# A change to a kernel

A Trainium2 kernel in raw Bass. Each change is traced through the code before it is run; then its result is given, and at the end why.

## The kernel

This version passes the check below. Parts that the changes do not touch are left out, as marked.

~~~python
import concourse.bass as bass
from concourse import mybir
from contextlib import ExitStack
F32 = mybir.dt.float32
I32 = mybir.dt.int32
ALU = mybir.AluOpType
ACT = mybir.ActivationFunctionType
AX = mybir.AxisListType
P = 128
B = 8
T = 512
D = 512
E = 1024
N = 16
R = 64
TT = T // P
DT = D // P
ET = E // P
EPS = 1e-5
NEG = -1.0e30
SP_CAP = 40.0
NW, NB, BQ, BK, FS, FH, N2W, N2B = range(8)
# ... lines 23 to 29 stand in the diff
        for engine in set(self.by):
            self.per[engine] = self.by.count(engine)
        self.n = len(self.by)
    def full(self, b, name, k=0):
        return (b + 1) * self.n + self.first[name] + k + 1
    def drained(self, b, name, k=0):
        at = self.first[name] + k
        engine = self.by[at]
        return engine, (b + 1) * self.per[engine] + self.by[: at + 1].count(engine)
    def before(self, b, name, k, ring):
        at = self.first[name] + k - ring
        if at >= 0:
            engine = self.by[at]
# ... lines 43 to 48 stand in the diff
    def take(self, name):
        self.held.append(self.nc.alloc_semaphore(name=name))
# ... lines 51 to 55 left out
def prologue(nc, sems, d, mod_all, banks):
    with ExitStack() as ctx:
        sb = lambda n, s, t=F32: ctx.enter_context(nc.sbuf_tensor("pro_" + n, s, t))
# ... lines 59 to 73 left out
        full, drained, mod_step, ada_ready = sem("full"), sem("drained"), sem("mod_step"), sem("ada_ready")
# ... lines 75 to 77 left out
        with nc.Block() as block:
# ... lines 79 to 151 left out
            def _(dve):
# ... lines 153 to 187 left out
                for s in range(2):
                    for m in range(8):
# ... lines 190 to 193 left out
                        dve.tensor_copy(fused[i % 2][:, :], banks[3 + i % 2][:, :]).then_inc(fused_ready, 1)
                dve.wait_ge(fused_full, 18)
                dve.tensor_tensor(mod_all["bzc"][:, :], banks[5][:, 0:16], mod_all["ssm_cols"][:, BC:BC + 16], ALU.add)
def attention_layer(nc, sems, d, mod_all, banks, layer, x_in, x_out):
    H = (16, 8, 16)[layer]
# ... lines 199 to 211 stand in the diff
    UNITS = TT * H
    with ExitStack() as ctx:
        sb = lambda n, s, t=F32: ctx.enter_context(nc.sbuf_tensor(pre + n, s, t))
# ... lines 215 to 217 left out
        rows = sb("rows", [P, 3, D])
# ... lines 219 to 221 left out
        keep_in = sb("keep_in", [P, B * TT], I32 if layer == 0 else F32)
        keep = sb("keep", [P, B * TT])
# ... lines 224 to 235 stand in the diff
        y_stats = sb("y_stats", [P, TT, 6])
        y_mv = sb("y_mv", [P, TT, 2])
        y_rstd = sb("y_rstd", [P, TT])
        k_max = sb("k_max", [P, DT])
        k_sum = sb("k_sum", [P, DT])
        q_max = sb("q_max", [P, TT, H])
        q_sum = sb("q_sum", [P, TT, H])
# ... lines 243 to 253 stand in the diff
        x_loaded = [sem(f"x_loaded{j}") for j in range(2)]
        mask_loaded = [sem(f"mask_loaded{j}") for j in range(2)]
        x_stored = [sem(f"x_stored{j}") for j in range(2)]
        psum_full = sem("psum_full")
        drained = {"act": sem("act_drained"), "dve": sem("dve_drained")}
        mask_ready, stats_ready, mv_ready = sem("mask_ready"), sem("stats_ready"), sem("mv_ready")
        var_ready, rstd_ready, xn_ready, xb_ready = sem("var_ready"), sem("rstd_ready"), sem("xn_ready"), sem("xb_ready")
        k_max_ready, k_exp_ready, rk_ready = sem("k_max_ready"), sem("k_exp_ready"), sem("rk_ready")
        k_norm_ready = sem("k_norm_ready")
        q_max_ready, q_sub_ready, q_exp_ready = sem("q_max_ready"), sem("q_sub_ready"), sem("q_exp_ready")
        q_sum_ready, v_ready, out_ready = sem("q_sum_ready"), sem("v_ready"), sem("out_ready")
# ... lines 265 to 267 left out
        pt_full, pt_ready, pv_done, y_drained = sem("pt_full"), sem("pt_ready"), sem("pv_done"), sem("y_drained")
        def wait_bank(pe, b, name, k):
# ... lines 270 to 288 stand in the diff
        def transposes(pe, b, name, src):
            for k in range(4):
                wait_bank(pe, b, name, k)
                for i in range(4):
                    last = pe.transpose(bank_of(name, k)[:, i * P:(i + 1) * P], src[:, i, k * P:(k + 1) * P],
                                        ident[:, :])
                last.then_inc(psum_full, 1)
        def project_t(pe, b, name, weight):
            for m in range(DT):
                wait_bank(pe, b, name, m)
                for k in range(DT):
                    last = pe.matmul(bank_of(name, m)[:, :], weight[:, k, m * P:(m + 1) * P], xn_t[:, k, :],
                                     start=(k == 0), stop=(k == DT - 1))
                last.then_inc(psum_full, 1)
        def project(pe, b, name, src_t, weight):
            for t in range(TT):
                wait_bank(pe, b, name, t)
                for k in range(DT):
                    last = pe.matmul(bank_of(name, t)[:, :], src_t[:, k, t * P:(t + 1) * P], weight[:, k, :],
# ... lines 308 to 314 stand in the diff
                    if g > 0:
                        pe.wait_ge(s_drained, b * UNITS + g * HG + i - HG + 1)
                    head = slice(dh * i, dh * (i + 1))
# ... lines 318 to 399 left out
        with nc.Block() as block:
            @block.sync
            def _(sp):
# ... lines 403 to 408 left out
                sp.dma_start(rows[:, :, :].rearrange("p r n -> p (r n)"),
                             d["att_rows"][layer:layer + 1, :].broadcast_to([P, 3 * D])).then_inc(w_loaded, 16)
                sp.dma_start(ident[:, :], d["ident"]).then_inc(w_loaded, 16)
                sp.dma_start(block_mask[:, :], d["block_masks"][:, 1 if dh == 64 else 0, :]).then_inc(w_loaded, 16)
                sp.dma_start(keep_in[:, :], d[f"mask{layer}_t"]).then_inc(w_loaded, 16)
                def load(b, j):
# ... lines 415 to 449 stand in the diff
            def _(pool):
# ... lines 451 to 521 stand in the diff
                            wait_bank(pe, b, "A", g)
# ... lines 523 to 553 stand in the diff
                    dve.tensor_scalar(keep[:, :], keep_in[:, :], 1.0, None, ALU.not_equal).then_inc(const_ready, 1)
# ... lines 555 to 557 left out
                col = lambda v, k: cols[:, v * DT + k:v * DT + k + 1]
                def norm_stats(b, src, out, agg, stats_sem, agg_sem):
                    for t in range(TT):
                        dve.bn_stats(out[:, t, :], src[:, t, :]).then_inc(stats_sem, 1)
                    for t in range(TT):
# ... lines 563 to 569 stand in the diff
                                          ).then_inc(mask_ready, 1)
# ... lines 571 to 603 stand in the diff
                        dve.wait_ge(rk_ready, b + 1)
# ... lines 605 to 608 left out
                    for t in range(TT):
                        dve.wait_ge(psum_full, st.full(b, "V", t))
                        dve.tensor_tensor(v_tm[:, t, :], bank_of("V", t)[:, :], rows[:, 1, :], ALU.add
                                          ).then_inc(drained["dve"], 1)
                        dve.wait_ge(*wait_drained(b, "V", t))
                        dve.tensor_scalar(v_tm[:, t, :], v_tm[:, t, :], keep[:, bass.ds(b * TT + t, 1)], None, ALU.mult
                                          ).then_inc(v_ready, 1)
# ... lines 616 to 623 stand in the diff
                            dve.wait_ge(psum_full, st.full(b, "A", g))
                            if layer == 0:
                                ins = dve.tensor_tensor(attn[:, g, :], bank_of("A", g)[:, 0:P], block_mask[:, :],
                                                        ALU.mult)
                            else:
                                ins = dve.scalar_tensor_tensor(attn[:, g, :], bank_of("A", g)[:, 0:P],
                                                               k_sum[:, g:g + 1], block_mask[:, :], ALU.mult, ALU.mult)
                            ins.then_inc(drained["dve"], 1)
                        dve.wait_ge(q_sum_ready, 2 * b + 2)
                        for t in range(TT):
                            dve.wait_ge(psum_full, st.full(b, "Y", t))
                            dve.tensor_tensor(y[:, t, :].rearrange("p (h e) -> p h e", e=dh),
                                              bank_of("Y", t)[:, :].rearrange("p (h e) -> p h e", e=dh),
                                              q_sum[:, t, :].unsqueeze(2).broadcast_to([P, H, dh]), ALU.mult
# ... lines 638 to 656 stand in the diff
    plan = []
    for p in range(PARTS):
        plan += [(f"Z1{p}", 2, "act"), (f"O{p}", 1, "dve")]
# ... lines 660 to 662 left out
    st = Stages(plan)
    RING = 2
    def bank_of(name, k):
        return banks[6 if name[:2] == "Z1" else 7 if name[0] == "O" else 6 + (st.first[name] + k) % RING]
    GE = 4
    UNITS = 4
    STEPS = UNITS * N
# ... lines 670 to 673 left out
    with ExitStack() as ctx:
        sb = lambda n, s, t=F32: ctx.enter_context(nc.sbuf_tensor("ssm_" + n, s, t))
# ... lines 676 to 689 left out
        skip, xs, xn = work[:, 0], work[:, 1], work[:, 2]
        x = sb("x", [P, TT, D])
        xn_t = sb("xn_t", [P, DT, T])
# ... lines 693 to 709 left out
        w_loaded, const_ready, passed = sem("w_loaded"), sem("const_ready"), sem("passed")
        half_ready, w_out_loaded = sem("half_ready"), sem("w_out_loaded")
        x_loaded, x_stored, ada_loaded, gate_loaded = sem("x_loaded"), sem("x_stored"), sem("ada_loaded"), sem("gate_loaded")
        resid_stored, resid_loaded = sem("resid_stored"), sem("resid_loaded")
        ring_loaded = [sem(f"ring_loaded{i}") for i in range(2)]
        full = sem("full")
        drained = {"act": sem("act_drained"), "dve": sem("dve_drained")}
        stats_ready, mv_ready, var_ready, rstd_ready = sem("stats_ready"), sem("mv_ready"), sem("var_ready"), sem("rstd_ready")
        stats2_ready, mv2_ready, var2_ready, rstd2_ready = sem("stats2_ready"), sem("mv2_ready"), sem("var2_ready"), sem("rstd2_ready")
        xn_ready, xs_ready, xn2_ready, resid_ready = sem("xn_ready"), sem("xs_ready"), sem("xn2_ready"), sem("resid_ready")
# ... lines 720 to 724 left out
        silu_ready, gated, out_ready = sem("silu_ready"), sem("gated"), sem("out_ready")
        def wait_drained(b, name, k):
            engine, count = st.drained(b, name, k)
            return drained[engine], count
        def ring_count(b, name, i):
            return (b * 12 + (BUILT[name] * 4 + 4) + i + 1) * 16
        def batches(eng, before, body, after):
            before()
            body(0, True, False)
            with eng.Fori(1, B - 1) as b:
# ... lines 735 to 755 stand in the diff
                sp.dma_start(ident[:, :], d["ident"]).then_inc(w_loaded, 16)
# ... lines 757 to 759 left out
                sp.dma_start(bf_row[:, :], d["bf_row"].broadcast_to([P, D])).then_inc(w_loaded, 16)
# ... lines 761 to 836 left out
                def norms(b):
                    rsqrt(b, mv, rstd, mv_ready, var_ready, rstd_ready)
                    rsqrt(b, mv2, rstd2, mv2_ready, var2_ready, rstd2_ready)
                    rows = lambda row: row.unsqueeze(1).broadcast_to([P, TT, D])
                    pool.tensor_tensor(skip, xs, rows(bf_row[:, :]), ALU.add).then_inc(resid_ready, 1)
                    pool.wait_ge(resid_ready, b * 3 + 1)
                    pool.tensor_tensor(skip, skip, rows(ada[:, 2, :]), ALU.mult).then_inc(resid_ready, 1)
                    pool.wait_ge(resid_ready, b * 3 + 2)
                    pool.wait_ge(xn_ready, (b + 1) * TT)
                    pool.tensor_tensor(x[:, :, :], skip, x[:, :, :], ALU.add).then_inc(resid_ready, 1)
# ... lines 847 to 864 left out
                def body(b, first, last):
                    pool.wait_ge(resid_ready, (b + 1) * 3)
                    pool.wait_ge(full, st.full(b - 1, "T", DT - 1))
                    direction(b, 0)
                    if not last:
                        pool.wait_ge(x_loaded, (b + 2) * 16)
                        norms(b + 1)
                        pool.wait_ge(resid_ready, (b + 2) * 3)
                        pool.wait_ge(full, st.full(b, "T", DT - 1))
                    direction(b, 1)
# ... lines 875 to 878 left out
            def _(act):
# ... lines 880 to 885 left out
                def drain(b, name, k, out, func, bank=None, **kw):
                    act.wait_ge(full, st.full(b, name, k))
                    act.activation(out, bank_of(name, k if bank is None else bank)[:, :], func, **kw
                                   ).then_inc(drained["act"], 1)
# ... lines 890 to 898 left out
                    out = tile({"Z0": z[0], "Z1": z[1], "MX": mx}[name])
# ... lines 900 to 908 left out
                def norms(b):
                    for k in range(DT):
                        drain(b, "T", k, xn_t[:, k, :], ACT.Identity, scale=cols[:, G2 + k:G2 + k + 1],
                              bias=cols[:, B2 + k:B2 + k + 1])
# ... lines 913 to 946 left out
                def deltas(b, sums):
                    sums()
                    if not isinstance(b, int) or b >= 0:
                        act.wait_ge(gated, (b + 1) * ET)
                    act.wait_ge(*wait_drained(b, "Z0", ET - 1))
                    softplus((b + 1) * 2, direct=True)
                def before():
                    for j in range(2):
                        load_ring("Z0", j, j)
                    around_front(act, drained["act"], "act", lambda: norms(-1),
                                 lambda: [drain_tile(-1, "Z0", m, m % 2, "Z1") for m in range(ET)], deltas)
                def body(b, first, last):
                    act.wait_ge(dbu_ready, SPARE + b * STEPS)
                    unit(b, 0, 0, "Z1", "MX")
                    act.wait_ge(full, st.full(b, "Y00", 0))
                    unit(b, 0, 1, "MX", None if last else "Z0")
                    act.wait_ge(*wait_drained(b, "MX", ET - 1))
                    for m in range(ET):
# ... lines 965 to 977 stand in the diff
                        deltas(b, lambda: None)
                act.preload_act_table_set("natural_log_exp_and_others")
                batches(act, before, body, lambda: None)
            @block.tensor
            def _(pe):
                pe.sem_inc(turned, 1)
# ... lines 984 to 993 left out
                def norms(b):
                    pe.wait_ge(xn2_ready, (b + 2) * TT)
                    for k in range(DT):
                        wait_bank(b, "T", k)
                        for t in range(TT):
                            last = pe.transpose(bank_of("T", k)[:, t * P:(t + 1) * P], xn[:, t, k * P:(k + 1) * P], ident[:, :])
                        last.then_inc(full, 1)
# ... lines 1001 to 1024 left out
                def unit(b, s, g, name, first=False):
# ... lines 1026 to 1041 left out
                    if name == "Z1":
                        pe.wait_ge(*wait_drained(b - 1, "DL0", ET - 1))
                        for p in range(PARTS):
                            for j in range(2):
                                if 2 * p + j > 0:
                                    pe.wait_ge(*wait_drained(b, f"Z1{p if j else p - 1}", 1 - j))
# ... lines 1048 to 1054 stand in the diff
                            wait_bank(b, name, k)
                        pe.sem_inc(passed, 1)
                        base = st.drained(b, name, 0)[1]
# ... lines 1058 to 1075 left out
                        tile(-1, "Z0", m // 2, m % 2)
                def deltas(b, sums):
                    pe.wait_ge(*wait_drained(b, "Z0", ET - 1))
                    dbc(b, 0)
                    sums()
                    dbc_turned(b, 0)
                    dl(b, 0)
# ... lines 1083 to 1085 left out
                def body(b, first, last):
                    unit(b, 0, 0, "Z1", first)
                    sums(b, 0, 0)
                    unit(b, 0, 1, "MX")
                    pe.wait_ge(*wait_drained(b, f"Z1{PARTS - 1}", 1))
                    dbc(b, 1)
# ... lines 1092 to 1098 stand in the diff
                    dl(b, 1)
                    if not last:
                        pe.wait_ge(*wait_drained(b, "T", DT - 1))
                        pe.sem_inc(passed, 1)
                    unit(b, 1, 0, None)
                    sums(b, 1, 0)
# ... lines 1105 to 1120 stand in the diff
                batches(pe, before, body, after)
            @block.vector
            def _(dve):
                dve.sem_inc(added, TT)
                dve.sem_inc(scanned, SCANNED)
# ... lines 1126 to 1200 left out
                def unit(b, s, g, first=False):
# ... lines 1202 to 1226 left out
                    if (s, g) == (0, 0):
                        for n in range(2, N, 2):
                            scan(base + n, 0)
                            add(base + n - 1, n - 1)
                            scan(base + n + 1, 1)
# ... lines 1232 to 1238 stand in the diff
                            n = pair * 2
                            scan(base + n, 0)
                            add(base + n - 1, n - 1)
                            scan(base + n + 1, 1)
                            add(base + n, n)
                    add(base + N - 1, N - 1)
# ... lines 1245 to 1251 stand in the diff
                        dve.tensor_tensor(y_sum[:, g * GE + e, :], bank_of(f"Y{s}{g}", e)[:, :],
                                          y_sum[:, g * GE + e, :], ALU.add).then_inc(drained["dve"], 1)
                def gating(b, g):
                    dve.wait_ge(*wait_drained(b, f"Y1{g}", GE - 1))
                    for m in range(g * GE, (g + 1) * GE):
                        dve.wait_ge(silu_ready, b * ET + m + 1)
                        dve.tensor_tensor(mx[:, m, :], y_sum[:, m, :], mx[:, m, :], ALU.mult).then_inc(gated, 1)
                def deltas(b, sums):
                    dbc(b, 0, None if isinstance(b, int) and b < 0 else b * 32 + 32)
                    sums()
                    dbc_turned(b, 0)
                    softplus(b, 0, (b + 1) * 2)
                    dve.wait_ge(*wait_drained(b, "TC0", 0))
# ... lines 1265 to 1269 left out
                def body(b, first, last):
# ... lines 1271 to 1289 left out
                    unit(b, 1, 0)
                    sums(b, 1, 0)
# ... lines 1292 to 1300 stand in the diff
                    for t in range(TT):
                        output(B, t)
                batches(dve, before, body, after)
def program(nc, d, out):
    with ExitStack() as ctx:
        banks = [ctx.enter_context(nc.psum_tensor(f"bank{i}", [P, 512], F32)) for i in range(8)]
        sb = lambda n, s: ctx.enter_context(nc.sbuf_tensor(n, s, F32))
# ... lines 1308 to 1336 left out
    col = lambda a: a.reshape(-1, P).T
# ... lines 1338 to 1386 left out
~~~

## The check

Each version is built for the chip and then run in the instruction-level simulator with its race detector on. The run must end, and the outputs must be finite and agree with the reference within bounds. A version can fail by a data race, a semaphore race, a deadlock, NaN or inf, wrong values, a read of memory that it has not written, or a refusal by the build. The simulator fills memory that was never written with NaN and refuses most reads of bytes that still belong to an earlier tile.

## Change 1, to the kernel above

~~~diff
--- before.py
+++ after.py
@@ -23,7 +23,7 @@
 G2, B2, BX, BC, BZ, BDT, DPC = 0, 4, 8, 16, 32, 40, 56
 class Stages:
     def __init__(self, plan):
-        self.first, self.by, self.per = {}, [], {}
+        self.plan, self.first, self.by, self.per = plan, {}, [], {}
         for name, n, engine in plan:
             self.first[name] = len(self.by)
             self.by += [engine] * n
@@ -43,6 +43,16 @@
             return engine, (b + 1) * self.per[engine] + self.by[: at + 1].count(engine)
         engine = self.by[at + self.n]
         return engine, b * self.per[engine] + self.by[: at + self.n + 1].count(engine)
+def absent(stages, eng, semaphore, by, b, first, n=1):
+    plan = stages.plan
+    at = [i[0] for i in plan].index(first)
+    count = lambda part: sum(k for _, k, engine in part if by in ("pe", engine))
+    if not count(plan[at:at + n]):
+        return
+    before = (b + 1) * count(plan) + count(plan[:at])
+    if not isinstance(before, int) or before > 0:
+        eng.wait_ge(semaphore, before)
+    eng.sem_inc(semaphore, count(plan[at:at + n]))
 class LayerSemaphores:
     def __init__(self, nc):
         self.nc, self.held = nc, []
@@ -199,13 +209,16 @@
     dh = D // H
     linear = layer < 2
     if linear:
-        plan = [("T", 4, "act"), ("K", 4, "dve"), ("Q", 4, "dve"), ("V", 4, "dve"), ("TK", 4, "act"),
-                ("A", 4, "dve"), ("TQ", 4, "act"), ("Y", 4, "dve"), ("TY", 4, "act"), ("O", 4, "dve")]
+        plan = [("V", 4, "dve"), ("TK", 4, "act"), ("TQ", 4, "act"), ("A", 4, "dve"), ("Y", 4, "dve"),
+                ("T", 4, "act"), ("K", 4, "dve"), ("TY", 4, "act"), ("Q", 4, "dve"), ("O", 4, "dve")]
     else:
-        plan = [("T", 4, "act"), ("K", 4, "act"), ("Q", 4, "act"), ("V", 4, "dve"),
-                ("YT", 4, "dve"), ("TY", 4, "act"), ("O", 4, "dve")]
+        plan = [("V", 4, "dve"), ("YT", 4, "dve"), ("T", 4, "act"), ("K", 4, "act"),
+                ("TY", 4, "act"), ("Q", 4, "act"), ("O", 4, "dve")]
     st = Stages(plan)
-    bank_of = lambda name, k: banks[(st.first[name] + k) % 8]
+    def bank_of(name, k):
+        if linear:
+            return banks[(st.first[name] + k) % 8]
+        return banks[(4 if name in ("V", "YT", "K", "Q") else 0) + k]
     pre = f"l{layer}_"
     HG = 4
     NG = H // HG
@@ -224,12 +237,12 @@
         mask_in = [sb(f"mask_in{j}", [P, T], I32 if layer == 0 else F32) for j in range(2)]
         mask_add = sb("mask_add", [P, T])
         x = [sb(f"x{j}", [P, TT, D]) for j in range(2)]
+        out = [sb(f"out{j}", [P, TT, D]) for j in range(2)]
         xn = sb("xn", [P, TT, D])
         xn_t = sb("xn_t", [P, DT, T])
         k_t = sb("k_t", [P, DT, T])
         v_tm = sb("v_tm", [P, TT, D])
         q_t = sb("q_t", [P, DT, T])
-        attn = sb("attn", [P, DT, P])
         stats = sb("stats", [P, TT, 6])
         mv = sb("mv", [P, TT, 2])
         rstd = sb("rstd", [P, TT])
@@ -243,11 +256,12 @@
         if linear:
             k_tm, q_tm, y = (sb(n, [P, TT, D]) for n in ("k_tm", "q_tm", "y"))
             h_t = sb("h_t", [P, DT, T])
+            attn = sb("attn", [P, DT, P])
         else:
             prob = sb("prob", [P, 2 * HG, T])
             prob_t = sb("prob_t", [P, 2, HG, TT, T])
             y_t = sb("y_t", [P, DT, T])
-            y, h_t = xn, xn_t
+            y, h_t = prob[:, 0:TT, :], prob[:, TT:2 * TT, :]
             s_max = sb("s_max", [P, TT * H])
         w_loaded, const_ready, passed = sem("w_loaded"), sem("const_ready"), sem("passed")
         half_ready = sem("half_ready")
@@ -270,19 +284,16 @@
             if linear:
                 engine, count = st.before(b, name, k, 8)
                 pe.wait_ge(drained[engine], count)
-            elif name == "T":
-                engine, count = st.drained(b - 1, "O", k)
-                pe.wait_ge(drained[engine], count)
-            elif name == "K":
-                engine, count = st.drained(b - 1, "TY", k)
-                pe.wait_ge(drained[engine], count)
-            elif name in ("Q", "V", "O"):
-                engine, count = st.drained(b, {"Q": "T", "V": "K", "O": "YT"}[name], k)
-                pe.wait_ge(drained[engine], count)
+            elif name in ("K", "TY", "Q", "O"):
+                pe.wait_ge(*wait_drained(b, {"K": "YT", "TY": "T", "Q": "K", "O": "TY"}[name], k))
+            elif name == "V":
+                pe.wait_ge(*wait_drained(b - 1, "Q", k))
         def batches(eng, body):
-            with eng.Fori(0, B // 2) as pair:
+            with eng.Fori(0, B // 2 - 1) as pair:
                 for j in range(2):
-                    body(pair * 2 + j, pair, j)
+                    body(pair * 2 + j, pair, j, False)
+            body(B - 2, B // 2 - 1, 0, False)
+            body(B - 1, B // 2 - 1, 1, True)
         def wait_drained(b, name, k):
             engine, count = st.drained(b, name, k)
             return drained[engine], count
@@ -308,7 +319,8 @@
                                      start=(k == 0), stop=(k == DT - 1))
                 last.then_inc(psum_full, 1)
         def attention_pe(pe, b):
-            pe.wait_ge(*wait_drained(b, "Q", DT - 1))
+            pe.wait_ge(*wait_drained(b - 1, "Q", DT - 1))
+            pe.wait_ge(*wait_drained(b - 1, "O", TT - 1))
             def scores(g):
                 quad, t = g // TT, g % TT
                 for i in range(HG):
@@ -415,35 +427,23 @@
                     sp.dma_start(x[j][:, :, :], x_in[b].rearrange("(t p) n -> p t n", p=P)).then_inc(x_loaded[j], 16)
                     sp.dma_start(mask_in[j][:, :], d[f"mask{layer}"][b].broadcast_to([P, T])).then_inc(mask_loaded[j], 16)
                 load(0, 0)
+                load(1, 1)
+                def body(b, pair, j, more):
+                    if more:
+                        sp.wait_ge(xb_ready, b + 1)
+                        sp.sem_inc(passed, 1)
+                        sp.wait_ge(mask_ready, b + 2)
+                        sp.sem_inc(passed, 1)
+                        load(b + 2, j)
+                    sp.wait_ge(out_ready, (b + 1) * TT)
+                    sp.sem_inc(passed, 1)
+                    sp.dma_start(x_out[b].rearrange("(t p) n -> p t n", p=P), out[j][:, :, :]
+                                 ).then_inc(x_stored[j], 16)
                 with sp.Fori(0, B // 2 - 1) as pair:
                     for j in range(2):
-                        b = pair * 2 + j
-                        if j == 0:
-                            sp.wait_ge(x_stored[1], pair * 16 + 16)
-                            sp.sem_inc(passed, 1)
-                            sp.wait_ge(mask_ready, b + 1)
-                            sp.sem_inc(passed, 1)
-                            load(b + 1, 1)
-                        sp.wait_ge(out_ready, (b + 1) * TT)
-                        sp.sem_inc(passed, 1)
-                        sp.dma_start(x_out[b].rearrange("(t p) n -> p t n", p=P), x[j][:, :, :]
-                                     ).then_inc(x_stored[j], 16)
-                        if j == 0:
-                            sp.wait_ge(x_stored[0], pair * 16 + 32)
-                            sp.sem_inc(passed, 1)
-                            sp.wait_ge(mask_ready, b + 2)
-                            sp.sem_inc(passed, 1)
-                            load(b + 2, 0)
-                b = B - 2
-                sp.wait_ge(x_stored[1], B // 2 * 16)
-                sp.wait_ge(mask_ready, b + 1)
-                sp.sem_inc(passed, 1)
-                load(b + 1, 1)
+                        body(pair * 2 + j, pair, j, True)
                 for j in range(2):
-                    sp.wait_ge(out_ready, (b + j + 1) * TT)
-                    sp.sem_inc(passed, 1)
-                    sp.dma_start(x_out[b + j].rearrange("(t p) n -> p t n", p=P), x[j][:, :, :]
-                                 ).then_inc(x_stored[j], 16)
+                    body(B - 2 + j, B // 2 - 1, j, False)
                 for j in range(2):
                     sp.wait_ge(x_stored[j], B // 2 * 16 + 16)
             @block.gpsimd
@@ -451,71 +451,108 @@
                 pool.memset(minus_half[:, :], -0.5).then_inc(half_ready, 1)
                 pool.wait_ge(half_ready, 1)
                 pool.wait_ge(w_loaded, 9 * 16)
-                def body(b, pair, j):
+                def norms(b, pair, j):
                     pool.wait_ge(mv_ready, (b + 1) * TT)
                     pool.sem_inc(passed, 1)
                     pool.tensor_scalar(rstd[:, :], mv[:, :, 1], EPS, 0.0, ALU.add, ALU.add).then_inc(var_ready, 1)
                     pool.wait_ge(var_ready, b + 1)
                     pool.tensor_tensor(rstd[:, :], rstd[:, :], minus_half[:, :], ALU.pow).then_inc(rstd_ready, 1)
+                    pool.wait_ge(x_stored[j], pair * 16 + 16)
+                    pool.sem_inc(passed, 1)
                     pool.wait_ge(xn_ready, (b + 1) * TT)
-                    pool.tensor_tensor(x[j][:, :, :], x[j][:, :, :],
+                    pool.tensor_tensor(out[j][:, :, :], x[j][:, :, :],
                                        rows[:, 2, :].unsqueeze(1).broadcast_to([P, TT, D]), ALU.add
                                        ).then_inc(xb_ready, 1)
+                def body(b, pair, j, last):
+                    if not last:
+                        norms(b + 1, pair + j, 1 - j)
                     pool.wait_ge(y_mv_ready, (b + 1) * TT)
                     pool.sem_inc(passed, 1)
                     pool.tensor_scalar(y_rstd[:, :], y_mv[:, :, 1], EPS, 0.0, ALU.add, ALU.add).then_inc(y_var_ready, 1)
                     pool.wait_ge(y_var_ready, b + 1)
                     pool.tensor_tensor(y_rstd[:, :], y_rstd[:, :], minus_half[:, :], ALU.pow).then_inc(y_rstd_ready, 1)
+                norms(0, 0, 0)
                 batches(pool, body)
             @block.scalar
             def _(act):
-                act.sem_inc(drained["act"], st.per["act"])
                 act.wait_ge(w_loaded, 9 * 16)
                 col = lambda v, k: cols[:, v * DT + k:v * DT + k + 1]
                 def drain(b, name, k, out, func, **kw):
                     act.wait_ge(psum_full, st.full(b, name, k))
                     act.activation(out, bank_of(name, k)[:, :], func, **kw).then_inc(drained["act"], 1)
-                def body(b, pair, j):
+                def next_norms(b):
                     for k in range(DT):
                         drain(b, "T", k, xn_t[:, k, :], ACT.Identity, scale=col(NW, k), bias=col(NB, k))
+                def next_k(b):
+                    for k in range(DT):
+                        drain(b, "K", k, k_t[:, k, :], ACT.Identity, bias=col(BK, k))
+                def next_q(b):
+                    for k in range(DT):
+                        drain(b, "Q", k, q_t[:, k, :], ACT.Identity, bias=col(BQ, k))
+                def next_exps(b):
+                    act.wait_ge(k_max_ready, 2 * (b + 2))
+                    for k in range(DT):
+                        act.activation(k_t[:, k, :], k_t[:, k, :], ACT.Exp, bias=k_max[:, k:k + 1],
+                                       accum_out=k_sum[:, k:k + 1]).then_inc(k_exp_ready, 1)
+                    for t in range(TT):
+                        act.wait_ge(q_sub_ready, (b + 1) * TT + t + 1)
+                        act.activation(q_tm[:, t, :], q_tm[:, t, :], ACT.Exp).then_inc(q_exp_ready, 1)
+                def body(b, pair, j, last):
                     if linear:
-                        act.wait_ge(k_max_ready, 2 * (b + 1))
-                        for k in range(DT):
-                            act.activation(k_t[:, k, :], k_t[:, k, :], ACT.Exp, bias=k_max[:, k:k + 1],
-                                           accum_out=k_sum[:, k:k + 1]).then_inc(k_exp_ready, 1)
-                        for t in range(TT):
-                            act.wait_ge(q_sub_ready, b * TT + t + 1)
-                            act.activation(q_tm[:, t, :], q_tm[:, t, :], ACT.Exp).then_inc(q_exp_ready, 1)
                         for t in range(TT):
                             drain(b, "TK", t, k_tm[:, t, :], ACT.Copy)
                         for k in range(DT):
                             drain(b, "TQ", k, q_t[:, k, :], ACT.Copy)
                     else:
-                        for k in range(DT):
-                            drain(b, "K", k, k_t[:, k, :], ACT.Identity, bias=col(BK, k))
-                        for k in range(DT):
-                            drain(b, "Q", k, q_t[:, k, :], ACT.Identity, bias=col(BQ, k))
                         attention_act(act, b)
+                    if last:
+                        absent(st, act, drained["act"], "act", b, "T", 2)
+                    else:
+                        next_norms(b)
+                        if not linear:
+                            next_k(b)
                     for k in range(DT):
                         drain(b, "TY", k, h_t[:, k, :], ACT.Silu,
                               scale=mod_all["gain"][:, layer, k, bass.ds(b, 1)],
                               bias=mod_all["shift"][:, layer, k, bass.ds(b, 1)])
+                    if last:
+                        absent(st, act, drained["act"], "act", b, "Q", 1)
+                    elif linear:
+                        next_exps(b)
+                    else:
+                        next_q(b)
+                first = [i[0] for i in plan].index("T")
+                absent(st, act, drained["act"], "act", -1, plan[0][0], first)
+                next_norms(-1)
+                if not linear:
+                    next_k(-1)
+                absent(st, act, drained["act"], "act", -1, "TY", 1)
+                if linear:
+                    next_exps(-1)
+                else:
+                    next_q(-1)
                 batches(act, body)
             @block.tensor
             def _(pe):
-                pe.sem_inc(psum_full, st.n)
                 pe.wait_ge(w_loaded, 9 * 16)
                 wq, wk, wv, wo = w
-                def body(b, pair, j):
-                    pe.wait_ge(xn_ready, (b + 1) * TT)
+                def next_k(b):
+                    pe.wait_ge(xn_ready, (b + 2) * TT)
                     transposes(pe, b, "T", xn)
                     pe.wait_ge(*wait_drained(b, "T", DT - 1))
                     project_t(pe, b, "K", wk)
+                def next_q(b):
                     if linear:
                         project(pe, b, "Q", xn_t, wq)
-                        project(pe, b, "V", xn_t, wv)
+                    else:
+                        project_t(pe, b, "Q", wq)
+                def body(b, pair, j, last):
+                    project(pe, b, "V", xn_t, wv)
+                    if linear:
                         pe.wait_ge(k_norm_ready if layer == 0 else k_exp_ready, (b + 1) * DT)
                         transposes(pe, b, "TK", k_t)
+                        pe.wait_ge(q_exp_ready, (b + 1) * TT)
+                        transposes(pe, b, "TQ", q_tm)
                         pe.wait_ge(v_ready, (b + 1) * TT)
                         pe.wait_ge(*wait_drained(b, "TK", TT - 1))
                         for g in range(DT):
@@ -523,31 +560,41 @@
                             for t in range(TT):
                                 k_part, v_part = (i[:, t, g * P:(g + 1) * P] for i in (k_tm, v_tm))
                                 lhs_t, rhs = (v_part, k_part) if layer == 0 else (k_part, v_part)
-                                last = pe.matmul(bank_of("A", g)[:, 0:P], lhs_t, rhs, start=(t == 0),
-                                                 stop=(t == TT - 1))
-                            last.then_inc(psum_full, 1)
-                        pe.wait_ge(q_exp_ready, (b + 1) * TT)
-                        transposes(pe, b, "TQ", q_tm)
+                                last_ins = pe.matmul(bank_of("A", g)[:, 0:P], lhs_t, rhs, start=(t == 0),
+                                                     stop=(t == TT - 1))
+                            last_ins.then_inc(psum_full, 1)
                         pe.wait_ge(*wait_drained(b, "A", DT - 1))
                         pe.wait_ge(*wait_drained(b, "TQ", DT - 1))
                         for t in range(TT):
                             wait_bank(pe, b, "Y", t)
                             for g in range(DT):
-                                last = pe.matmul(bank_of("Y", t)[:, g * P:(g + 1) * P], q_t[:, g, t * P:(t + 1) * P],
-                                                 attn[:, g, :], start=True, stop=True)
-                            last.then_inc(psum_full, 1)
-                    else:
-                        project_t(pe, b, "Q", wq)
-                        project(pe, b, "V", xn_t, wv)
+                                last_ins = pe.matmul(bank_of("Y", t)[:, g * P:(g + 1) * P],
+                                                     q_t[:, g, t * P:(t + 1) * P], attn[:, g, :],
+                                                     start=True, stop=True)
+                            last_ins.then_inc(psum_full, 1)
+                    else:
                         attention_pe(pe, b)
+                    if last:
+                        absent(st, pe, psum_full, "pe", b, "T", 2)
+                    else:
+                        next_k(b)
                     pe.wait_ge(yn_ready, (b + 1) * TT)
                     transposes(pe, b, "TY", y)
+                    if last:
+                        absent(st, pe, psum_full, "pe", b, "Q", 1)
+                    else:
+                        next_q(b)
                     pe.wait_ge(*wait_drained(b, "TY", DT - 1))
                     project(pe, b, "O", h_t, wo)
+                first = [i[0] for i in plan].index("T")
+                absent(st, pe, psum_full, "pe", -1, plan[0][0], first)
+                next_k(-1)
+                absent(st, pe, psum_full, "pe", -1, "TY", 1)
+                next_q(-1)
+                absent(st, pe, psum_full, "pe", -1, "O", 1)
                 batches(pe, body)
             @block.vector
             def _(dve):
-                dve.sem_inc(drained["dve"], st.per["dve"])
                 dve.sem_inc(mask_ready, 1)
                 dve.wait_ge(w_loaded, 9 * 16)
                 if layer == 0:
@@ -563,7 +610,7 @@
                         dve.wait_ge(stats_sem, b * TT + t + 1)
                         dve.sem_inc(passed, 1)
                         dve.bn_aggr(agg[:, t, :], out[:, t, :]).then_inc(agg_sem, 1)
-                def body(b, pair, j):
+                def mask(b, pair, j):
                     dve.wait_ge(mask_loaded[j], pair * 16 + 16)
                     if layer == 0:
                         dve.tensor_scalar(mask_add[:, :], mask_in[j][:, :], 1.0, NEG, ALU.is_equal, ALU.mult
@@ -571,33 +618,44 @@
                     else:
                         dve.tensor_scalar(mask_add[:, :], mask_in[j][:, :], 1.0, 1.0e6, ALU.subtract, ALU.mult
                                           ).then_inc(mask_ready, 1)
+                def norms(b, pair, j):
+                    if linear:
+                        mask(b, pair, j)
                     dve.wait_ge(x_loaded[j], pair * 16 + 16)
                     norm_stats(b, x[j], stats, mv, stats_ready, mv_ready)
                     dve.wait_ge(rstd_ready, b + 1)
+                    if not isinstance(b, int) or b > 0:
+                        dve.wait_ge(psum_full, st.full(b - 2, "T", DT - 1))
                     for t in range(TT):
                         dve.tensor_scalar(xn[:, t, :], x[j][:, t, :], mv[:, t, 0:1], rstd[:, t:t + 1],
                                           ALU.subtract, ALU.mult).then_inc(xn_ready, 1)
-                    dve.wait_ge(mask_ready, b + 2)
-                    if linear:
-                        for k in range(DT):
-                            dve.wait_ge(psum_full, st.full(b, "K", k))
-                            dve.scalar_tensor_tensor(k_t[:, k, :], bank_of("K", k)[:, :], col(BK, k), mask_add[:, :],
-                                                     ALU.add, ALU.add).then_inc(drained["dve"], 1)
-                            dve.wait_ge(*wait_drained(b, "K", k))
-                            last = dve.reduce_max(k_max[:, k:k + 1], k_t[:, k, :], AX.X)
-                        last.then_inc(k_max_ready, 1)
-                        dve.wait_ge(k_max_ready, 2 * b + 1)
-                        dve.tensor_scalar(k_max[:, :], k_max[:, :], -1.0, None, ALU.mult).then_inc(k_max_ready, 1)
-                        for t in range(TT):
-                            dve.wait_ge(psum_full, st.full(b, "Q", t))
-                            dve.tensor_tensor(q_tm[:, t, :], bank_of("Q", t)[:, :], rows[:, 0, :], ALU.add
-                                              ).then_inc(drained["dve"], 1)
-                            dve.wait_ge(*wait_drained(b, "Q", t))
-                            heads = q_tm[:, t, :].rearrange("p (h e) -> p h e", e=dh)
-                            dve.tensor_reduce(q_max[:, t, :], heads, AX.X, ALU.max).then_inc(q_max_ready, 1)
-                            dve.wait_ge(q_max_ready, b * TT + t + 1)
-                            dve.tensor_tensor(heads, heads, q_max[:, t, :].unsqueeze(2).broadcast_to([P, H, dh]),
-                                              ALU.subtract).then_inc(q_sub_ready, 1)
+                def next_k(b):
+                    dve.wait_ge(mask_ready, b + 3)
+                    for k in range(DT):
+                        dve.wait_ge(psum_full, st.full(b, "K", k))
+                        dve.scalar_tensor_tensor(k_t[:, k, :], bank_of("K", k)[:, :], col(BK, k), mask_add[:, :],
+                                                 ALU.add, ALU.add).then_inc(drained["dve"], 1)
+                        dve.wait_ge(*wait_drained(b, "K", k))
+                        last = dve.reduce_max(k_max[:, k:k + 1], k_t[:, k, :], AX.X)
+                    last.then_inc(k_max_ready, 1)
+                    dve.wait_ge(k_max_ready, 2 * b + 3)
+                    dve.tensor_scalar(k_max[:, :], k_max[:, :], -1.0, None, ALU.mult).then_inc(k_max_ready, 1)
+                def next_q(b):
+                    for t in range(TT):
+                        dve.wait_ge(psum_full, st.full(b, "Q", t))
+                        dve.tensor_tensor(q_tm[:, t, :], bank_of("Q", t)[:, :], rows[:, 0, :], ALU.add
+                                          ).then_inc(drained["dve"], 1)
+                        dve.wait_ge(*wait_drained(b, "Q", t))
+                        heads = q_tm[:, t, :].rearrange("p (h e) -> p h e", e=dh)
+                        dve.tensor_reduce(q_max[:, t, :], heads, AX.X, ALU.max).then_inc(q_max_ready, 1)
+                        dve.wait_ge(q_max_ready, (b + 1) * TT + t + 1)
+                        dve.tensor_tensor(heads, heads, q_max[:, t, :].unsqueeze(2).broadcast_to([P, H, dh]),
+                                          ALU.subtract).then_inc(q_sub_ready, 1)
+                def body(b, pair, j, last):
+                    if not linear:
+                        mask(b, pair, j)
+                    if not last:
+                        norms(b + 1, pair + j, 1 - j)
                     if linear:
                         dve.wait_ge(k_exp_ready, (b + 1) * DT)
                         dve.reciprocal(k_sum[:, :], k_sum[:, :]).then_inc(rk_ready, 1)
@@ -616,8 +674,9 @@
                     if linear:
                         for t in range(TT):
                             dve.wait_ge(q_exp_ready, b * TT + t + 1)
-                            last = dve.reduce_sum(q_sum[:, t, :], q_tm[:, t, :].rearrange("p (h e) -> p h e", e=dh), AX.X)
-                        last.then_inc(q_sum_ready, 1)
+                            last_ins = dve.reduce_sum(q_sum[:, t, :], q_tm[:, t, :].rearrange("p (h e) -> p h e", e=dh),
+                                                      AX.X)
+                        last_ins.then_inc(q_sum_ready, 1)
                         dve.wait_ge(q_sum_ready, 2 * b + 1)
                         dve.reciprocal(q_sum[:, :, :], q_sum[:, :, :]).then_inc(q_sum_ready, 1)
                         for g in range(DT):
@@ -638,19 +697,33 @@
                                               ).then_inc(drained["dve"], 1)
                         dve.wait_ge(*wait_drained(b, "Y", TT - 1))
                     else:
+                        dve.wait_ge(mask_ready, b + 2)
                         attention_dve(dve, b)
                     norm_stats(b, y, y_stats, y_mv, y_stats_ready, y_mv_ready)
                     dve.wait_ge(y_rstd_ready, b + 1)
                     for t in range(TT):
                         dve.tensor_scalar(y[:, t, :], y[:, t, :], y_mv[:, t, 0:1], y_rstd[:, t:t + 1],
                                           ALU.subtract, ALU.mult).then_inc(yn_ready, 1)
+                    if last:
+                        absent(st, dve, drained["dve"], "dve", b, "T", 2)
+                        absent(st, dve, drained["dve"], "dve", b, "Q", 1)
+                    elif linear:
+                        next_k(b)
+                        next_q(b)
                     dve.wait_ge(xb_ready, b + 1)
                     for t in range(TT):
                         dve.wait_ge(psum_full, st.full(b, "O", t))
-                        ins = dve.tensor_tensor(x[j][:, t, :], bank_of("O", t)[:, :], x[j][:, t, :], ALU.add)
-                        ins.then_inc(drained["dve"], 1)
+                        dve.tensor_tensor(out[j][:, t, :], bank_of("O", t)[:, :], out[j][:, t, :], ALU.add
+                                          ).then_inc(drained["dve"], 1)
                     dve.wait_ge(*wait_drained(b, "O", TT - 1))
                     dve.sem_inc(out_ready, TT)
+                first = [i[0] for i in plan].index("T")
+                absent(st, dve, drained["dve"], "dve", -1, plan[0][0], first)
+                norms(0, 0, 0)
+                if linear:
+                    next_k(-1)
+                    next_q(-1)
+                absent(st, dve, drained["dve"], "dve", -1, "O", 1)
                 batches(dve, body)
 def ssm_layer(nc, sems, d, mod_all, banks, x_in, x_out):
     PARTS = 4
@@ -735,21 +808,12 @@
                 body(b, False, False)
             body(B - 1, False, True)
             after()
-        def absent(eng, name, by, b, first, n):
-            at = [i[0] for i in plan].index(first)
-            count = lambda stages: sum(k for _, k, engine in stages if by in ("pe", engine))
-            if not count(plan[at:at + n]):
-                return
-            before = (b + 1) * count(plan) + count(plan[:at])
-            if before > 0:
-                eng.wait_ge(name, before)
-            eng.sem_inc(name, count(plan[at:at + n]))
         def around_front(eng, name, by, norms, columns, deltas):
-            absent(eng, name, by, -1, "Z10", 13)
+            absent(st, eng, name, by, -1, "Z10", 13)
             norms()
-            absent(eng, name, by, -1, "DL1", 2)
+            absent(st, eng, name, by, -1, "DL1", 2)
             columns()
-            deltas(-1, lambda: absent(eng, name, by, -1, "Y11", 1))
+            deltas(-1, lambda: absent(st, eng, name, by, -1, "Y11", 1))
         with nc.Block() as block:
             @block.sync
             def _(sp):
@@ -965,13 +1029,13 @@
                         act.activation(mx[:, m, :], mx[:, m, :], ACT.Silu).then_inc(silu_ready, 1)
                     act.preload_act_table_set("natural_log_exp_and_others")
                     if last:
-                        absent(act, drained["act"], "act", b, "T", 1)
+                        absent(st, act, drained["act"], "act", b, "T", 1)
                     else:
                         norms(b)
                     softplus(b * 2 + 1)
                     unit(b, 1, 0, None)
                     if last:
-                        absent(act, drained["act"], "act", b, "Z0", 1)
+                        absent(st, act, drained["act"], "act", b, "Z0", 1)
                         unit(b, 1, 1, None)
                     else:
                         unit(b, 1, 1, "Z0", "Z1")
@@ -1048,7 +1112,7 @@
                                 tile(b, "Z1", p, j)
                                 turn(p, j, not first)
                             if first:
-                                absent(pe, full, "pe", b, f"O{p}", 1)
+                                absent(st, pe, full, "pe", b, f"O{p}", 1)
                         return
                     if name:
                         for k in range(RING):
@@ -1092,7 +1156,7 @@
                     sums(b, 0, 1)
                     dbc_turned(b, 1)
                     if last:
-                        absent(pe, full, "pe", b, "T", 1)
+                        absent(st, pe, full, "pe", b, "T", 1)
                         pe.wait_ge(*wait_drained(b, "TC1", 0))
                     else:
                         norms(b)
@@ -1105,16 +1169,16 @@
                     if last:
                         pe.wait_ge(*wait_drained(b, "Y10", GE - 1))
                         unit(b, 1, 1, None)
-                        absent(pe, full, "pe", b, "Z0", 2)
+                        absent(st, pe, full, "pe", b, "Z0", 2)
                         sums(b, 1, 1)
-                        absent(pe, full, "pe", b, "TC0", 2)
+                        absent(st, pe, full, "pe", b, "TC0", 2)
                     else:
                         unit(b, 1, 1, "Z0")
                         deltas(b, lambda: sums(b, 1, 1))
                 def after():
                     pe.wait_ge(gated, B * ET)
                     for t in range(TT):
-                        absent(pe, full, "pe", B, f"Z1{t}", 1)
+                        absent(st, pe, full, "pe", B, f"Z1{t}", 1)
                         if t > 0:
                             pe.wait_ge(*wait_drained(B, f"O{t - 1}", 0))
                         output(B, t)
@@ -1232,7 +1296,7 @@
                             if n % 4 == 0 and not first:
                                 output(b, n // 4 - 1)
                             elif n % 4 == 0:
-                                absent(dve, drained["dve"], "dve", b, f"O{n // 4 - 1}", 1)
+                                absent(st, dve, drained["dve"], "dve", b, f"O{n // 4 - 1}", 1)
                             add(base + n, n)
                     else:
                         with dve.Fori(1, N // 2) as pair:
@@ -1245,7 +1309,7 @@
                     if (s, g) == (0, 0) and not first:
                         output(b, PARTS - 1)
                     elif (s, g) == (0, 0):
-                        absent(dve, drained["dve"], "dve", b, f"O{PARTS - 1}", 1)
+                        absent(st, dve, drained["dve"], "dve", b, f"O{PARTS - 1}", 1)
                 def sums(b, s, g):
                     for e in range(GE):
                         dve.wait_ge(full, st.full(b, f"Y{s}{g}", e))
@@ -1292,9 +1356,9 @@
                     unit(b, 1, 1)
                     gating(b, 0)
                     if last:
-                        absent(dve, drained["dve"], "dve", b, "DBC0", 1)
+                        absent(st, dve, drained["dve"], "dve", b, "DBC0", 1)
                         last_sums(b)
-                        absent(dve, drained["dve"], "dve", b, "TC0", 2)
+                        absent(st, dve, drained["dve"], "dve", b, "TC0", 2)
                     else:
                         deltas(b, lambda: last_sums(b))
                 def after():
~~~

### Trace

1. Inventory in diff order.
   - `Stages` keeps `plan`, and `absent` moves to module level.
   - Attention plans are reordered, so T, K and Q at stage b serve batch b+1.
   - `bank_of` becomes fixed in the softmax layer.
   - `out[2]` is added, and `attn` becomes linear only.
   - In the softmax layer `y` and `h_t` become halves of `prob`.
   - `wait_bank` and `batches` change, and `attention_pe` opens with new waits.
   - SP loads two batches ahead. Pool writes `out[j]`.
   - ACT, PE and DVE bodies are split into `next_*` parts, with a front part at -1.
   - The remaining hunks change `absent` call signatures in the ssm layer.

2. Does layer 2 fit in SBUF?
   - `w`, four matrices as `wq, wk, wv, wo = w` suggests: 32 KiB. `rows` 6, masks 4+2.
   - `x` 16, `out` 16. `xn, xn_t, k_t, v_tm, q_t` 40.
   - `prob` 16, `prob_t` 64, `y_t` 8. That is 204 KiB = 208896 B.
   - Small tiles: ident 512, block_mask 512, keep pair 256, cols 128, both statistics groups 288, k_max and k_sum 32, q_max, q_sum and s_max 768, minus_half 16. These add 2512 B, giving 211408.
   - `mod_all`: gain 384, shift 384, ssm_cols 288, bzc 64. The total is about 212530 B.
   - The Trainium skill's SBUF page gives about 208 KiB usable (224 less 16), which is 212992 B. It fits by only a few hundred bytes. Some declarations are left out, so this stays a residual risk. The 2048 B of `attn` had to leave for it to fit.

3. Do the linear counts line up at the front?
   - n is 40, with 16 on act and 24 on dve. T starts at 20, K 24, TY 28, Q 32, O 36.
   - PE: `absent` adds 20, T and K bring 28, `absent` waits 28 and adds 4, Q brings 36, and `absent` waits 36 and adds 4. That makes 40.
   - ACT: 8, T to 12, `absent` waits 12 and adds 4, total 16. The Q count for act is zero, so nothing is added.
   - DVE: 12, K 16, Q 20, `absent` waits 20 and adds 4, total 24.
   - Each `sem_inc` follows a wait for all earlier increments. No two increments can meet one wait.

4. Softmax counts: n is 28, act 16, dve 12. The first ACT `absent` has count 0 and returns. T and K give 8, TY waits 8 and gives 12, Q 16. DVE gives 8, then O waits 8 and gives 12. On the last batch, b=7, ACT adds 8 for T and K after waiting 112, then TY, then 4 for Q after waiting 124, ending at 128. This closes.

5. Linear banks: is one overwritten early? V is 0-3, TK 4-7, TQ 0-3, A 4-7, Y 0-3, T 4-7, K 0-3, TY 4-7, Q 0-3, O 4-7. `before(..., 8)` names the previous user. For T0 at -1 it is slot 12, A0, dve count 5, and 12 are present. For V0 at b=0 it is slot 32, Q0, dve 17, reached by the front Q drain. Closed.

6. Softmax banks: V, YT, K and Q use 4-7; T, TY and O use 0-3.
   - K waits YT, Q waits K, next V waits Q(b-1), TY waits T, O waits TY, and scores wait O(b-1).
   - T has no bank wait. Scores drain under `s_drained`, and YT depends on finished attention output. The lines choosing the banks inside attention are left out.
   - The old opening wait on Q (old banks 0-3) now becomes O (new banks 0-3), plus Q(b-1) for data. That matches scores in 0-3.

7. Is `xn_t` replaced while V or Q needs it? PE order is V(b), ..., T(b), K(b), TY, Q(b), O, V(b+1). ACT rewrites `xn_t` only after T(b) is full, and the TensorE page states that matmuls complete in program order, so V(b) and Q(b-1) have read it. K waits for all T drains. `h_t` no longer shares `xn_t`, which V(b+1) needs. Closed.

8. Does `prob` clash with `y` and `h_t`? `y` is written at the YT drain, after PE has transposed the probabilities. `h_t` is written at the TY drain, later still. The next `prob` write needs scores(b+1), and those wait for O(b) drained, so TY and O have finished reading. Closed by `wait_drained(b - 1, "O", TT - 1)`.

9. `xn` for batch b+1 is written in body b. `st.full(b - 2, "T", DT - 1)` evaluated inside `norms(b+1)` is T at stage b-1, the one that read `xn(b)`. For `norms(1)` it is T of -1, value 24 in the linear case. Closed.

10. x, out and store order.
   - `load(b + 2, j)` waits `xb_ready >= b+1`. Pool reached that after `xn_ready`, so both DVE and Pool have read `x[j]`.
   - Pool writes `out[j]` after `x_stored[j] >= pair*16+16`. The old SP code waited on x_stored[1] >= 16 before any store, so the seed exists, and the final 80 agrees for both.
   - `norms(b+1, pair+j, 1-j)`: b=0 gives (1,0,1), b=1 gives (2,1,0), b=6 gives (7,3,1). The loop runs pairs 0-2, then 6 and 7. Loads reach batch 7.

11. Masks: the seed is 1. In the linear case `mask(b+1)` brings b+3, which `next_k(b)` waits for. In the softmax case `mask(b)` brings b+2, the value waited before attention. SP's b+2 protects `mask_in`. Closed.

12. Linear data: `next_k(b)` writes `k_t` after K(b) is full, behind TK(b). `k_max` is free since body b waited `k_exp_ready >= (b+1)*DT`. ACT rewrites `k_sum` only after `k_max_ready >= 2(b+2)`, which DVE raises after its A drains. `q_tm` follows TQ through Q full. At -1 the values are 2, 1, 4 and 4, all consistent.

13. Can the engines block each other? PE needs `yn_ready` for TY, and DVE reaches it before `next_k`. Q needs K drained, which follows. ACT does T, TY, then the exps, while DVE supplies maxima and Q. O needs only TY drained and bank drains. Pool's `norms(b+1)` waits for store b-1, issued after DVE ended b-1. SP's load b+1 waited for masks and sums of b-1 and, ahead of them in its queue, for the outputs of b-2. No cycle appears.

14. Names: `last` is now a body flag, and the printed instruction variables inside the bodies became `last_ins`. `last` in `next_k` is local. Every printed ssm `absent` call passes `st`, with the same counts.

15. No fault is found on the printed lines. The riskiest new access is `h_t` and `y` inside `prob`, closed by the O(b-1) wait ahead of scores. What remains is the narrow SBUF total and the unprinted attention banks. The forecast is a pass.

Verdict before the run: it passes the check (chance of passing: 75 in 100).

### Result

The version passed the check.

## Why change 1 passed

A near version failed with a data race:

~~~text
RaceCondition: Single-core race (core 0)
WRITE(l2_xn) without proper synchronization with prior op READ(l2_xn) which is PE instruction #3041, but this WRITE is only synchronized with PE instructions through #3040.
Prior Instruction I-6983 :  PE Matmult wait:S[l2_xn_ready]>=4 out=[dt.float32@bank0_set:[[512, 128], [1, 128]]] in=[dt.float32@l2_ident_set:[[128, 128], [1, 128]], dt.float32@l2_xn_set:[[2048, 128], [1, 128]]] start_tensor_calc=True stop_tensor_calc=True is_transpose=True tile_size=(128, 128) tile_position=(0, 0) 
[cut]
~~~

From that version to this one:

~~~diff
--- before.py
+++ after.py
@@ -216,5 +216,8 @@
                 ("TY", 4, "act"), ("Q", 4, "act"), ("O", 4, "dve")]
     st = Stages(plan)
-    bank_of = lambda name, k: banks[(st.first[name] + k) % 8]
+    def bank_of(name, k):
+        if linear:
+            return banks[(st.first[name] + k) % 8]
+        return banks[(4 if name in ("V", "YT", "K", "Q") else 0) + k]
     pre = f"l{layer}_"
     HG = 4
@@ -285,5 +288,5 @@
                 pe.wait_ge(*wait_drained(b, {"K": "YT", "TY": "T", "Q": "K", "O": "TY"}[name], k))
             elif name == "V":
-                pe.wait_ge(*wait_drained(b - 1, "O", k))
+                pe.wait_ge(*wait_drained(b - 1, "Q", k))
         def batches(eng, body):
             with eng.Fori(0, B // 2 - 1) as pair:
@@ -317,5 +320,6 @@
                 last.then_inc(psum_full, 1)
         def attention_pe(pe, b):
-            pe.wait_ge(*wait_drained(b, "Q", DT - 1))
+            pe.wait_ge(*wait_drained(b - 1, "Q", DT - 1))
+            pe.wait_ge(*wait_drained(b - 1, "O", TT - 1))
             def scores(g):
                 quad, t = g // TT, g % TT
@@ -621,4 +625,6 @@
                     norm_stats(b, x[j], stats, mv, stats_ready, mv_ready)
                     dve.wait_ge(rstd_ready, b + 1)
+                    if not isinstance(b, int) or b > 0:
+                        dve.wait_ge(psum_full, st.full(b - 2, "T", DT - 1))
                     for t in range(TT):
                         dve.tensor_scalar(xn[:, t, :], x[j][:, t, :], mv[:, t, 0:1], rstd[:, t:t + 1],
~~~

The easiest break is layer 2's `xn` being rewritten for batch 1 while PE is still transposing batch 0's. `norms(1)` now runs at the start of body 0. The line that keeps it right is `dve.wait_ge(psum_full, st.full(b - 2, "T", DT - 1))`: for b = 1 in layer 2 it waits for 0·28 + 8 + 3 + 1 = 12, that is 8 from `absent` plus the four T increments.

The near version lacks this line. Its message names a write of `l2_xn` against PE #3041, a transpose waiting for `l2_xn_ready` >= 4. That value is (-1 + 2)·4, the front T.

In the linear layers `next_k(-1)` makes DVE wait for K to be full, and K follows T on PE. In layer 2, ACT drains T and K, so DVE passed from `norms(0)` to `norms(1)` with no wait on PE. From body 1 on, the previous body's wait for O covers the earlier T.

The old kernel had that protection too: each `xn` write followed the previous batch's O.

The deciding rule comes from the message and the code: a write must be ordered after the earlier PE read. The Trainium skill's TensorE page adds that matmuls complete in program order, so the last T increment covers all the transposes. The chip was not run.

The trace in hindsight. Step 9 decided it: it found that the `psum_full` wait names the T that read `xn(b)`. It gave 24 for the linear case; layer 2, where the wait matters, needs 12.

Step 4 is false: "after waiting 112, then TY, then 4 for Q after waiting 124, ending at 128". With the front's 16 counted, `absent` at b = 7 waits 8·16 = 128 and adds 8, giving 136. TY gives 140, then Q waits 140 and ends at 144. The order still closes.

The pass settles the SBUF doubt of step 2, whose sum used some sizes whose declarations are not printed. Steps 6 and 8 rested on left-out attention lines; the pass settles them for the simulator.

To carry over. When a producer is moved one batch ahead into a single buffer, check in the first trip of each layer variant that the writing engine itself waits for the last read. A wait that covers it in one variant may disappear where another engine does the drains.
